# GpSimd side of the residual add: the instruction between the waits and the accumulating DMA, with a new one-column scratch tensor

A Trainium2 kernel in raw Bass, reviewed for correctness before it was run.

## The reference

~~~python
import numpy as np
import jax
import jax.numpy as jnp
def _softmax(x, axis=-1):
    return jax.nn.softmax(x, axis=axis)
def _gelu(x):
    return jax.nn.gelu(x, approximate=True)
def _silu(x):
    return jax.nn.silu(x)
def _sigmoid(x):
    return jax.nn.sigmoid(x)
def _layernorm(x, axis=-1, eps=1e-05):
    m = jnp.mean(x, axis=axis, keepdims=True)
    v = jnp.var(x, axis=axis, keepdims=True)
    return (x - m) / jnp.sqrt(v + eps)
def _scatter_add(tgt, idx, src, axis=0):
    return tgt.at[idx].add(src)
def _segment_sum(src, seg, n):
    return jax.ops.segment_sum(src, seg, n)
kernel_name = 'mk_sandwich_d1_jaxref_r4_c7c149'
def setup_inputs(seed: int=0):
    np.random.seed(seed)
    _w = jnp.asarray
    def _L0_attn_setup():
        import jax, jax.numpy as jnp
        import numpy as np
        D_MODEL = 256
        EXPAND = 2
        D_INNER = EXPAND * D_MODEL
        D_STATE = 16
        D_CONV = 4
        DT_RANK = D_INNER
        BATCH, SEQ = (2, 256)
        EPS = 1e-05
        def _rmsnorm(x, w):
            var = jnp.mean(jnp.square(x), axis=-1, keepdims=True)
            return x * jax.lax.rsqrt(var + EPS) * w
        def _forward(x, rms_w, W_in, conv_w, conv_b, W_x, W_dt, A_log, W_out):
            B, L, _ = x.shape
            residual = x
            xn = _rmsnorm(x, rms_w)
            xr = xn @ W_in
            xs, res = jnp.split(xr, 2, axis=-1)
            xc = jnp.transpose(xs, (0, 2, 1))
            xc = jnp.pad(xc, ((0, 0), (0, 0), (D_CONV - 1, 0)))
            xc = jax.lax.conv_general_dilated(xc, conv_w, window_strides=(1,), padding='VALID', dimension_numbers=('NCH', 'OIH', 'NCH'), feature_group_count=D_INNER)
            xc = xc + conv_b[None, :, None]
            xs = jax.nn.silu(jnp.transpose(xc, (0, 2, 1)))
            x_ssm = xs @ W_x
            dt, Bm, Cm = jnp.split(x_ssm, [D_INNER, D_INNER + D_STATE], axis=-1)
            dt = jax.nn.softplus(dt @ W_dt)
            A = -jnp.exp(A_log)
            A_disc = jnp.exp(A[None, None] * dt[..., None])
            Bx = dt[..., None] * Bm[:, :, None, :] * xs[..., None]
            def step(h, inp):
                Ad_t, Bx_t, C_t = inp
                h = Ad_t * h + Bx_t
                y = jnp.einsum('bdn,bn->bd', h, C_t)
                return (h, y)
            h0 = jnp.zeros((B, D_INNER, D_STATE), xs.dtype)
            _, ys = jax.lax.scan(step, h0, (jnp.transpose(A_disc, (1, 0, 2, 3)), jnp.transpose(Bx, (1, 0, 2, 3)), jnp.transpose(Cm, (1, 0, 2))))
            y = jnp.transpose(ys, (1, 0, 2))
            y = y * jax.nn.silu(res)
            out = y @ W_out
            return residual + out
        key = jax.random.key(seed)
        ks = jax.random.split(key, 9)
        s = 0.02
        return {'x': jax.random.normal(ks[0], (BATCH, SEQ, D_MODEL), jnp.float32), 'rms_w': jnp.ones((D_MODEL,), jnp.float32), 'W_in': jax.random.normal(ks[1], (D_MODEL, 2 * D_INNER), jnp.float32) * s, 'conv_w': jax.random.normal(ks[2], (D_INNER, 1, D_CONV), jnp.float32) * 0.2, 'conv_b': jax.random.normal(ks[3], (D_INNER,), jnp.float32) * 0.02, 'W_x': jax.random.normal(ks[4], (D_INNER, DT_RANK + 2 * D_STATE), jnp.float32) * s, 'W_dt': jax.random.normal(ks[5], (DT_RANK, D_INNER), jnp.float32) * s, 'A_log': jax.random.normal(ks[6], (D_INNER, D_STATE), jnp.float32), 'W_out': jax.random.normal(ks[7], (D_INNER, D_MODEL), jnp.float32) * s}
    _L0_attn_in = _L0_attn_setup()
    def _L0_ffn_setup():
        import jax, jax.numpy as jnp
        import numpy as np
        import math
        B, S, D = (4, 512, 256)
        E, DFF = (16, 512)
        CAP_FACTOR = 2.0
        ROUTER_HIDDEN = 128
        CAPACITY = int(math.ceil(S * CAP_FACTOR / E))
        key = jax.random.key(seed)
        ks = jax.random.split(key, 6)
        def uinit(k, shape, fan_in):
            bound = math.sqrt(3.0) * math.sqrt(1.0 / 3.0) / math.sqrt(fan_in)
            return jax.random.uniform(k, shape, jnp.float32, -bound, bound)
        return {'hidden_states': jax.random.normal(ks[0], (B, S, D), jnp.float32), 'router_w1': jax.random.normal(ks[1], (D, ROUTER_HIDDEN), jnp.float32) / math.sqrt(D), 'router_w2': jax.random.normal(ks[2], (ROUTER_HIDDEN, E), jnp.float32) / math.sqrt(ROUTER_HIDDEN), 'w1': uinit(ks[3], (E, D, DFF), D), 'w2': uinit(ks[4], (E, D, DFF), D), 'w3': uinit(ks[5], (E, DFF, D), DFF)}
    _L0_ffn_in = _L0_ffn_setup()
    _d = {'L0_attn_x': _L0_attn_in['x'], 'L0_attn_rms_w': _L0_attn_in['rms_w'], 'L0_attn_W_in': _L0_attn_in['W_in'], 'L0_attn_conv_w': _L0_attn_in['conv_w'], 'L0_attn_conv_b': _L0_attn_in['conv_b'], 'L0_attn_W_x': _L0_attn_in['W_x'], 'L0_attn_W_dt': _L0_attn_in['W_dt'], 'L0_attn_A_log': _L0_attn_in['A_log'], 'L0_attn_W_out': _L0_attn_in['W_out'], 'L0_ffn_router_w1': _L0_ffn_in['router_w1'], 'L0_ffn_router_w2': _L0_ffn_in['router_w2'], 'L0_ffn_w1': _L0_ffn_in['w1'], 'L0_ffn_w2': _L0_ffn_in['w2'], 'L0_ffn_w3': _L0_ffn_in['w3']}
    _x0 = _d['L0_attn_x']
    _d['L0_attn_x'] = jax.random.normal(jax.random.fold_in(jax.random.key(seed), 1), (2, 4096, 256), dtype=_x0.dtype)
    del _x0
    return _d
def reference(L0_attn_x, L0_attn_rms_w, L0_attn_W_in, L0_attn_conv_w, L0_attn_conv_b, L0_attn_W_x, L0_attn_W_dt, L0_attn_A_log, L0_attn_W_out, L0_ffn_router_w1, L0_ffn_router_w2, L0_ffn_w1, L0_ffn_w2, L0_ffn_w3):
    def _L0_attn_ref(x, rms_w, W_in, conv_w, conv_b, W_x, W_dt, A_log, W_out):
        import jax, jax.numpy as jnp
        import numpy as np
        D_MODEL = 256
        EXPAND = 2
        D_INNER = EXPAND * D_MODEL
        D_STATE = 16
        D_CONV = 4
        DT_RANK = D_INNER
        BATCH, SEQ = (2, 256)
        EPS = 1e-05
        def _rmsnorm(x, w):
            var = jnp.mean(jnp.square(x), axis=-1, keepdims=True)
            return x * jax.lax.rsqrt(var + EPS) * w
        def _forward(x, rms_w, W_in, conv_w, conv_b, W_x, W_dt, A_log, W_out):
            B, L, _ = x.shape
            residual = x
            xn = _rmsnorm(x, rms_w)
            xr = xn @ W_in
            xs, res = jnp.split(xr, 2, axis=-1)
            xc = jnp.transpose(xs, (0, 2, 1))
            xc = jnp.pad(xc, ((0, 0), (0, 0), (D_CONV - 1, 0)))
            xc = jax.lax.conv_general_dilated(xc, conv_w, window_strides=(1,), padding='VALID', dimension_numbers=('NCH', 'OIH', 'NCH'), feature_group_count=D_INNER)
            xc = xc + conv_b[None, :, None]
            xs = jax.nn.silu(jnp.transpose(xc, (0, 2, 1)))
            x_ssm = xs @ W_x
            dt, Bm, Cm = jnp.split(x_ssm, [D_INNER, D_INNER + D_STATE], axis=-1)
            dt = jax.nn.softplus(dt @ W_dt)
            A = -jnp.exp(A_log)
            A_disc = jnp.exp(A[None, None] * dt[..., None])
            Bx = dt[..., None] * Bm[:, :, None, :] * xs[..., None]
            def step(h, inp):
                Ad_t, Bx_t, C_t = inp
                h = Ad_t * h + Bx_t
                y = jnp.einsum('bdn,bn->bd', h, C_t)
                return (h, y)
            h0 = jnp.zeros((B, D_INNER, D_STATE), xs.dtype)
            _, ys = jax.lax.scan(step, h0, (jnp.transpose(A_disc, (1, 0, 2, 3)), jnp.transpose(Bx, (1, 0, 2, 3)), jnp.transpose(Cm, (1, 0, 2))))
            y = jnp.transpose(ys, (1, 0, 2))
            y = y * jax.nn.silu(res)
            out = y @ W_out
            return residual + out
        return _forward(x, rms_w, W_in, conv_w, conv_b, W_x, W_dt, A_log, W_out)
    def _L0_ffn_ref(hidden_states, router_w1, router_w2, w1, w2, w3):
        import jax, jax.numpy as jnp
        import numpy as np
        import math
        B, S, D = (4, 512, 256)
        E, DFF = (16, 512)
        CAP_FACTOR = 2.0
        ROUTER_HIDDEN = 128
        CAPACITY = int(math.ceil(S * CAP_FACTOR / E))
        b, s, d = hidden_states.shape
        e = w1.shape[0]
        cap = CAPACITY
        router_logits = jax.nn.silu(hidden_states @ router_w1) @ router_w2
        expert_probs = jax.nn.softmax(router_logits.transpose(0, 2, 1), axis=-1)
        expert_weights, token_indices = jax.lax.top_k(expert_probs, cap)
        expert_weights = expert_weights / (expert_weights.sum(-1, keepdims=True) + 1e-09)
        expert_inputs = jax.vmap(lambda h, i: h[i])(hidden_states, token_indices)
        gate = jax.nn.silu(jnp.einsum('becd,edf->becf', expert_inputs, w1))
        value = jnp.einsum('becd,edf->becf', expert_inputs, w2)
        expert_out = jnp.einsum('becf,efd->becd', gate * value, w3)
        weighted = expert_out * expert_weights[..., None]
        def combine(idx, vals):
            return jnp.zeros((s, d), vals.dtype).at[idx.reshape(-1)].add(vals.reshape(-1, d))
        output = jax.vmap(combine)(token_indices, weighted)
        return output
    x = L0_attn_x
    x = x + _layernorm(_L0_attn_ref(_layernorm(x, axis=-1), L0_attn_rms_w, L0_attn_W_in, L0_attn_conv_w, L0_attn_conv_b, L0_attn_W_x, L0_attn_W_dt, L0_attn_A_log, L0_attn_W_out), axis=-1)
    x = x + _layernorm(_L0_ffn_ref(_layernorm(x, axis=-1), L0_ffn_router_w1, L0_ffn_router_w2, L0_ffn_w1, L0_ffn_w2, L0_ffn_w3), axis=-1)
    return x
_drawn_inputs = setup_inputs
def setup_inputs(seed=0):
    import zlib
    import numpy as np
    out = dict(_drawn_inputs(seed))
    spreads = {'L0_attn_rms_w': (1.0, 0.6)}
    factors = {'L0_attn_W_in': 8.0,
     'L0_attn_conv_w': 8.0,
     'L0_attn_conv_b': 8.0,
     'L0_attn_W_x': 8.0,
     'L0_attn_W_dt': 8.0,
     'L0_attn_A_log': 8.0,
     'L0_attn_W_out': 8.0}
    for name, (base, spread) in spreads.items():
        noise = np.random.default_rng([zlib.crc32(name.encode()), seed]).standard_normal(out[name].shape)
        drawn = base * np.exp(spread * noise) if base else spread * noise
        out[name] = jnp.asarray(drawn.astype(out[name].dtype))
    for name, factor in factors.items():
        out[name] = (out[name] * factor).astype(out[name].dtype)
    return out
~~~

## The kernel before

This version passed the check below.

Parts that the change does not touch are left out, as marked.

~~~python
from contextlib import ExitStack
import concourse.bass as bass
from concourse import mybir
ALU = mybir.AluOpType
ACT = mybir.ActivationFunctionType
AX = mybir.AxisListType
F32 = mybir.dt.float32
U32 = mybir.dt.uint32
P = 128
T = 512
SUB = T // P
DM = 256
DI = 512
NS = 16
TAPS = 4
KC = DM // P
DC = DI // P
UNITS = 64
QUADS = UNITS // 4
EPS = 1e-5
ROUTER = 128
E = 16
DFF = 512
CAP = 64
FC = DFF // P
CW = DM + 4
R = 2 * E
SEGS = 4
TAKEN = -3.0e38
EXPERT = 2 * KC * DFF + FC * DM
RING, ROOM = 11, 8
FIRST_LOADED = 5
AHEAD = 2
HALO = TAPS - 1
XW = T + HALO
REP_DMAS = 16 * 16
BC_DMAS = 4 * 16
PREP = dict(
# ... lines 39 to 45 left out
FIRST_SLOT = PREP["pe_turn"][0]
POST = dict(
# ... lines 48 to 50 left out
HEAD_AT = 30
EARLY = (2, 3, 4, 5, 10, 11, 12, 16, 27, 28, 29, 30, 31, 32, 33, 44, 45, 46, 47, 48, 49, 50, 51, 52)
EARLY_TOKENS = 54
EARLY_EXP = 3
EARLY_LOAD, WEIGHTS_LOAD, EARLY_STORE, TABLE_STORE = 40, 3, 62, 30
SUM_AFTER = 10
GATED_AT = 9
VECTOR_QUADS = (0, 2, 4, 6, 8, 10, 12, 13, 14, 15)
POOL_QUADS = (1, 3, 5, 7, 9, 11)
NV, NP = len(VECTOR_QUADS), len(POOL_QUADS)
SPREADS = ((0, 0, 0, 15), (2, 1, 2, 14), (1, 0, 13, 12), (3, 0, 15, 13))
USES = ([("turn", k) for k in range(KC)] + [(name, m) for m in range(DC) for name in ("in", "xs")] + [("bc", 0)]
        + [("dt", c) for c in range(DC)])
NU = len(USES)
# ... lines 65 to 83 left out
    if isinstance(value, int) and value <= 0:
        return
    eng.wait_ge(sem, value)
def sandwich(nc, x, rms_w, W_in, conv_w, conv_b, W_x, W_dt, A_log, W_out, r_w1, r_w2, w1, w2, w3, out):
    B, S, _ = x.shape
    assert B == 2 and S % T == 0
    TILES = B * (S // T)
    xf = x.rearrange("b s d -> (b s) d")
    outf = out.rearrange("b s d -> (b s) d")
    late_s = S - T
    width = SEGS * CAP + T
    hid_dram = nc.dram_tensor("hidden_scratch", [B * S, 2 * DM], F32, kind="Internal").ap()
    acc_dram = nc.dram_tensor("combine_scratch", [B * S, CW], F32, kind="Internal").ap()
    lg_dram = nc.dram_tensor("logits_scratch", [B * E, S], F32, kind="Internal").ap()
    bc_dram = nc.dram_tensor("bc_scratch", [2, 2, 4, 4, T], F32, kind="Internal").ap()
    tab_dram = nc.dram_tensor("token_table", [R * width, 1], U32, kind="Internal").ap()
    with ExitStack() as whole:
        def sem(name):
            return whole.enter_context(nc.semaphore(name))
        def sb(name, shape, dt=F32):
            return whole.enter_context(nc.sbuf_tensor(name, shape, dt))
        ident = sb("ident", [P, P])
        mhalf = sb("mhalf", [P, 2 * SUB])
        sel = Selection()
        sel.segment = late_s // SEGS
        sel.width = width
        sel.room = sb("room", [P, ROOM * EXPERT])
        sel.xt = sb("xt", [P, SUB * DM])
        sel.lg = sel.xt[:, 0:sel.segment]
        sel.xnt = sb("xnt", [P, KC * T])
        sel.cand = sel.xnt[0:R, 0:width]
        sel.best = sb("best", [P, CAP])
        sel.place = sb("place", [P, CAP], U32)
        sel.placef = sb("placef", [P, CAP])
        sel.token = sb("token", [P, CAP], U32)
        sel.mass = sb("mass", [P, 1])
        sel.negm = sb("negm", [P, 1])
        sel.seg0 = sb("seg0", [P, 1])
        sel.second = sb("second", [P, 1])
        sel.first_row = sb("first_row", [P, 1])
        sel.ramp = sb("ramp", [R, R])
        sel.row_base = sb("row_base", [R, 1])
        sel.of_batch = sb("of_batch", [R, B])
        sel.pick = sb("pick", [R, E])
        sel.masses = sb("masses", [R, SEGS + 1])
        sel.d_wt = [sem(f"expert_loaded_{r}") for r in range(RING)]
        sel.d_cand, sel.d_mass, sel.d_last, sel.d_tab = (sem("candidates_loaded"), sem("masses_loaded"), sem("last_logits_loaded"),
                                                         sem("table_stored"))
        scan_layers(nc, sem, TILES, S, ident, mhalf, sel, xf, outf, rms_w, W_in, conv_w, conv_b, W_x, W_dt, A_log, W_out,
                    r_w1, r_w2, w1, w2, w3, hid_dram, acc_dram, lg_dram, bc_dram, tab_dram)
        experts(nc, sem, B, S, ident, mhalf, sel, outf, w1, w2, w3, hid_dram, acc_dram, tab_dram)
def scan_layers(nc, sem, TILES, S, ident, mhalf, sel, xf, outf, rms_w, W_in, conv_w, conv_b, W_x, W_dt, A_log, W_out,
                r_w1, r_w2, w1, w2, w3, hid_dram, acc_dram, lg_dram, bc_dram, tab_dram):
    with ExitStack() as ctx:
        def sb(name, shape, dt=F32):
            return ctx.enter_context(nc.sbuf_tensor(name, shape, dt))
        def ps(name, shape):
            return ctx.enter_context(nc.psum_tensor(name, shape, F32))
        pa = ps("pa", [P, 3, T])
        pb = ps("pb", [P, 2, T])
        py = ps("py", [P, T])
        pp = ps("pp", [P, T])
        po = ps("po", [P, T])
        w_in = sb("w_in", [P, KC, 2 * DI])
        w_conv = sb("w_conv", [P, DC, TAPS, P])
        cw = sb("cw", [P, DC, TAPS])
        w_dtx = sb("w_dtx", [P, DC, DI])
        w_bc = sb("w_bc", [P, DC, 2 * NS])
        w_out = sb("w_out", [P, DC, DM])
        rw1 = sb("rw1", [P, KC, ROUTER])
        rw2 = sb("rw2", [P, E])
        cb = sb("cb", [P, DC])
        rms = sb("rms", [P, KC])
        a_nat = sb("a_nat", [P, DC, NS])
        neg_a = sb("neg_a", [P, UNITS])
        blk = sb("blk", [P, 32])
        sel_b = sb("sel_b", [4 * NS, 4, P])
        zeros = sb("zeros", [P, CW])
        xt = sel.xt[:].rearrange("p (s d) -> p s d", s=SUB)
        xnt = sel.xnt[:].rearrange("p (k t) -> p k t", k=KC)
        xsp = sb("xsp", [P, 2, XW])
        xo = sb("xo", [P, SUB, DM])
        eps = sb("eps", [P, 2])
        st = sb("st", [P, SUB, 6])
        mv = sb("mv", [P, SUB, 2])
        var = sb("var", [P, 2 * SUB])
        rs = sb("rs", [P, 2 * SUB])
        mean = sb("mean", [P, SUB])
        nm = sb("nm", [P, SUB])
        pad = sb("pad", [P, 1], U32)
        r1 = sb("r1", [P, 2, SUB])
        halo = sb("halo", [P, 2, DC, HALO])
        xs = sb("xs", [P, DC, T])
        gate = sb("gate", [P, 2, DC, T])
        bc = sb("bc", [4 * NS, T])
        du = sb("du", [P, DC, 2, T])
        rep = sel.room[:, 16 * T:32 * T].rearrange("p (c j k t) -> p c j k t", c=2, j=4, k=2)
        b_rep = sb("b_rep", [P, 2, T])
        c_rep = sel.room[:, 40 * T:48 * T].rearrange("p (i g t) -> p i g t", i=2, g=4)
        bq = sel.room[:, 32 * T:40 * T].rearrange("p (q j t) -> p q j t", q=2, j=4)
        h = sel.room[:, 0:16 * T].rearrange("p (q j t) -> p q j t", q=4, j=4)
        carry = sb("carry", [P, 2, UNITS])
        z = sb("z", [P, SUB, DM])
        st2 = sb("st2", [P, SUB, 6])
        pad2 = sb("pad2", [P, 1], U32)
        mv2 = sb("mv2", [P, SUB, 2])
        var2 = sb("var2", [P, SUB])
        mean2 = sb("mean2", [P, SUB])
        rs2 = sb("rs2", [P, SUB])
        nm2 = sb("nm2", [P, SUB])
        late = sb("late", [P, DC * T])
        hid = late[:, 0:SUB * DM].rearrange("p (s d) -> p s d", s=SUB)
        ht = late[:, SUB * DM:].rearrange("p (k t) -> p k t", k=KC)
        logs = late[:].rearrange("p (c t) -> p c t", c=DC)
        wxs, wxt, wdt = h[:, 0], h[:, 1], h[:, 2]
        d_wx, d_win, d_conv, d_wdt, d_alog, d_wout, d_zero = (
            sem("w_x_loaded"), sem("w_in_loaded"), sem("conv_loaded"), sem("w_dt_loaded"), sem("a_log_loaded"),
            sem("w_out_loaded"), sem("zeros_stored"))
        s_id, s_const, s_sel, s_zero, s_win, s_nega = (
            sem("identity_step"), sem("constants_ready"), sem("selectors_step"), sem("zeros_ready"), sem("w_in_scaled"),
            sem("neg_a_step"))
        s_arow, s_wxt, s_wxc, s_wp, s_wpc = (sem("a_spread"), sem("w_x_transposed"), sem("w_x_copied"),
                                             sem("w_dtx_product"), sem("w_dtx_copied"))
        s_exp, s_scan, s_carry = sem("decay_ready"), sem("h_ready"), sem("carry_saved")
        s_bd, s_bp = sem("even_inputs_ready"), sem("odd_inputs_ready")
        s_hc, s_sum, s_gate = sem("hc_ready"), sem("y_summed"), sem("y_gated")
        d_x, s_st, s_pw, s_nm, s_xn = (sem("x_loaded"), sem("stats_step"), sem("rstd_ready"), sem("mean_scaled"),
                                       sem("x_normalised"))
        s_r1, s_halo = sem("r1_kept"), sem("halo_kept")
        s_pp, s_free = sem("prep_bank_full"), sem("prep_bank_free")
        s_xs, s_sg = sem("xs_ready"), sem("gate_ready")
        s_res, s_rese = sem("residual_product"), sem("residual_copied")
        d_bcs, d_crep, d_brep, s_brep = (sem("bc_stored"), sem("c_loaded"), sem("b_loaded"),
                                         [sem(f"b_spread_{n}") for n in range(len(SPREADS))])
        s_abs, s_sp, s_o1, s_ln, s_s, s_o2 = (sem("softplus_abs"), sem("softplus_exp"), sem("softplus_head"),
                                              sem("softplus_ln"), sem("softplus_sum"), sem("softplus_rest"))
        s_dt, s_u = sem("dt_ready"), sem("u_ready")
        d_rep = [sem(f"rep_loaded_{c}") for c in range(DC)]
        d_xo, s_wo, s_z, s_dp, s_pw2, s_nm2 = (sem("xo_loaded"), sem("out_product"), sem("z_ready"), sem("post_step"),
                                               sem("post_rstd"), sem("post_mean_scaled"))
        s_z2, s_x1, d_x1, s_hid, d_hid = (sem("z_normalised"), sem("x1_ready"), sem("x1_stored"), sem("hid_ready"),
                                          sem("hid_stored"))
        s_ht, s_hte, s_rh, s_raw, s_rs, s_w2, s_lg, d_lg = (
            sem("ht_bank"), sem("ht_copied"), sem("router_hidden"), sem("router_copied"), sem("router_silu"),
            sem("logits_bank"), sem("logits_ready"), sem("logits_stored"))
        s_pre, s_late, d_early, s_ks, s_negm, s_mass, s_seg, s_tok = (
            sem("selection_constant"), sem("late_tokens_ready"), sem("logits_loaded"), sem("selection_step"), sem("maximum_negated"),
            sem("mass_ready"), sem("candidates_ready"), sem("tokens_ready"))
        s_tok_step = sem("places_copied")
        late_f = xo[0:R, 0:2, :].rearrange("p s d -> p (s d)")
        late_u = xo[0:R, 2:4, :].rearrange("p s d -> p (s d)").bitcast(U32)
        table = tab_dram.rearrange("(r c) o -> r (c o)", c=sel.width)
        def rows(i, par):
            if isinstance(i, int):
                return par * S + (i // 2) * T
            return (i - par) * (T // 2) + par * S
        def all_steps(eng, run):
            run(0, 0, False, False, True, True, True)
            run(1, 1, False, True, True, True, True)
            with eng.Fori(0, (TILES - 4) // 2) as k:
                run(2 * k + 2, 0, True, True, True, True, True)
                run(2 * k + 3, 1, True, True, True, True, True)
            run(TILES - 2, 0, True, True, True, True, False)
            run(TILES - 1, 1, True, True, True, False, False)
            run(TILES, 0, True, True, False, False, False)
            run(TILES + 1, 1, True, False, False, False, False)
        with nc.Block() as block:
            @block.sync
            def _(sp):
                def settled(*values):
                    for value in values:
                        if not isinstance(value, int):
                            sp.compute_val(value)
                def load_x(i, par):
                    atleast(sp, s_pp, NU * (i - 1) + KC)
                    sp.dma_start(xt[:], xf[bass.ds(rows(i, par), T), :].rearrange("(s p) d -> p s d", p=P)).then_inc(d_x, 16)
                def load_xo(i, par):
                    atleast(sp, s_x1, 16 * i)
                    if isinstance(i, int) and i == 0:
                        sp.wait_ge(sel.d_tab, 16)
                    sp.dma_start(xo[:], xf[bass.ds(rows(i, par), T), :].rearrange("(s p) d -> p s d", p=P)).then_inc(d_xo, 16)
                def prep(t, i, par):
                    if t == PREP["store_bc"]:
                        sp.wait_ge(s_free, NU * i + use("bc") + 1)
                        sp.dma_start(bc_dram[par].rearrange("w g r t -> (w g r) t"), bc[32 * par:32 * par + 32, :]).then_inc(d_bcs, 16)
                    if t == PREP["load_c"]:
                        settled(16 * (i + 1), QUADS * (i - 1))
                        sp.wait_ge(d_bcs, 16 * (i + 1))
                        atleast(sp, s_hc, QUADS * (i - 1))
                        for r in range(4):
                            sp.dma_start(c_rep[32 * r:32 * r + 32, par],
                                         bc_dram[par, 1, :, r, :].unsqueeze(0).broadcast_to((32, 4, T))).then_inc(d_crep, 16)
                    if t == PREP["load_b"]:
                        atleast(sp, s_bp, NP * i)
                        for r in range(4):
                            sp.dma_start(b_rep[32 * r:32 * r + 32],
                                         bc_dram[par, 0, 1::2, r, :].unsqueeze(0).broadcast_to((32, 2, T))).then_inc(d_brep, 16)
                    for c in range(DC):
                        if t == PREP["rep"][c]:
                            ready = DC * i + c + 1
                            tile, quad = (i - 1, 4 * (c + 2) + 4) if c < 2 else (i, 4 * (c - 2) + 4)
                            used, even, odd = (UNITS * tile + 4 * quad, NV * tile + made_by(VECTOR_QUADS, quad),
                                               NP * tile + made_by(POOL_QUADS, quad))
                            settled(ready, used, even, odd)
                            sp.wait_ge(s_dt, ready)
                            sp.wait_ge(s_u, ready)
                            atleast(sp, s_exp, used)
                            atleast(sp, s_bd, even)
                            atleast(sp, s_bp, odd)
                            for r in range(4):
                                for j in range(4):
# ... lines 295 to 741 left out
            def _(v):
# ... lines 743 to 780 left out
                def post(t, j, par):
                    for half, at in enumerate(POST["dve_z"]):
                        if t == at:
# ... lines 784 to 789 left out
                            for s in (2 * half, 2 * half + 1):
                                ins = v.scalar_tensor_tensor(out=z[:, s, :], in0=xo[:, s, :], scalar=r1[:, par, s:s + 1],
                                                             in1=po[:, (s % 2) * DM:(s % 2 + 1) * DM], op0=ALU.mult,
                                                             op1=ALU.add)
                            ins.then_inc(s_z, 1)
# ... lines 795 to 803 left out
                def inputs(quad, i):
# ... lines 805 to 813 left out
                    v.tensor_tensor(bq[:, quad % 2], rep[:, c % 2, :, 1, :],
                                    pb[:, pb_bank, :].unsqueeze(1).broadcast_to((P, 4, T)), ALU.mult).then_inc(s_bd, 1)
                def scan(t, i, par):
                    quad = t // 4
# ... lines 818 to 826 left out
                    v.tensor_tensor_scan(h[:, quad % 4, t % 4, :], pa[:, decay_bank(t), :], bq[:, quad % 2, t % 4, :],
                                         carry[:, par, t:t + 1], ALU.mult, ALU.add).then_inc(s_scan, 1)
                def gated(c, i, par):
                    v.wait_ge(s_sum, QUADS * i + 4 * c + 4)
                    v.wait_ge(s_sg, i + 1)
                    v.tensor_tensor(gate[:, par, c, :], py[:], gate[:, par, c, :], ALU.mult).then_inc(s_gate, 1)
                def early(t):
                    if t in EARLY:
# ... lines 835 to 842 left out
                        if kind == 1:
                            v.wait_ge(s_ks, 2 * r + 1)
                            if r == 0:
                                v.tensor_scalar(sel.negm[:], sel.best[:, 0:1], -1.0, None, ALU.mult).then_inc(s_negm, 1)
                            found = v.max_index(sel.place[:, 8 * r:8 * r + 8], eight, sel.lg)
                            if r == CAP // 8 - 1:
# ... lines 849 to 858 left out
                def constants():
# ... lines 860 to 867 left out
                    v.wait_ge(s_pre, 1)
                    v.tensor_scalar(sel.first_row[:], sel.second[:], float(S), sel.seg0[:], ALU.mult, ALU.add)
                    v.tensor_scalar(late_f[:, 0:1], sel.second[0:R], float(S), float(S - T), ALU.mult, ALU.add).then_inc(s_pre, 1)
                    done = 2
                    for k in range((R - 1).bit_length()):
                        w = 2 ** k
                        v.wait_ge(s_pre, done)
                        v.tensor_scalar(sel.ramp[:, w:2 * w], sel.ramp[:, 0:w], float(w * sel.width), None, ALU.add).then_inc(s_pre, 1)
                        done += 1
                    for k in range((T - 1).bit_length()):
                        w = 2 ** k
                        v.wait_ge(s_pre, done)
                        v.tensor_scalar(late_f[:, w:2 * w], late_f[:, 0:w], float(w), None, ALU.add).then_inc(s_pre, 1)
                        done += 1
                    v.wait_ge(s_pre, done)
                    v.tensor_copy(late_u, late_f).then_inc(s_late, 1)
                    v.tensor_tensor(sel.ramp[:], sel.ramp[:], ident[0:R, 0:R], ALU.mult).then_inc(s_pre, 1)
                    v.wait_ge(s_pre, done + 1)
                    v.tensor_reduce(sel.row_base[:], sel.ramp[:], AX.X, ALU.add)
                def step(i, par, has_late, has_prev, has_cur, has_next, has_second):
                    for t in range(UNITS):
                        if has_cur:
                            scan(t, i, par)
                        if t % 4 == 1:
                            quad = t // 4 + 1
                            if quad < QUADS and has_cur and quad in VECTOR_QUADS:
                                inputs(quad, i)
                            elif quad == QUADS and has_next:
                                inputs(0, i + 1)
                        if has_cur:
                            prep(UNITS + t, i, par)
                        if has_next:
                            prep(t, i + 1, 1 - par)
                        if has_second:
                            prep(t - UNITS, i + 2, par)
                            head(t - HEAD_AT, i + 2)
                        if t == GATED_AT and has_prev:
                            gated(DC - 1, i - 1, 1 - par)
                        if t % 16 == GATED_AT and t > 16 and has_cur:
                            gated(t // 16 - 1, i, par)
                        if has_prev:
                            post(t, i - 1, 1 - par)
                        if has_prev and not has_cur:
                            early(t)
                v.memset(mhalf[:], -0.5).then_inc(s_const, 1)
                v.memset(eps[:, 0:1], EPS)
                v.memset(eps[:, 1:2], EPS * EPS)
                v.memset(halo[:], 0.0).then_inc(s_const, 1)
                for t in range(UNITS - HEAD_AT):
                    head(t, 0)
                v.memset(zeros[:], 0.0).then_inc(s_zero, 1)
                v.memset(carry[:], 0.0).then_inc(s_const, 1)
                v.wait_ge(d_win, 32)
                for k in range(KC):
                    ins = v.tensor_scalar(w_in[:, k, :], w_in[:, k, :], rms[:, k:k + 1], None, ALU.mult)
                ins.then_inc(s_win, 1)
                v.wait_ge(d_conv, 32)
                v.wait_ge(s_id, 3)
                for c in range(DC):
                    for tap in range(TAPS):
                        ins = v.tensor_scalar(w_conv[:, c, tap, :], ident[:], cw[:, c, tap:tap + 1], None, ALU.mult)
                ins.then_inc(s_win, 1)
                v.wait_ge(s_id, 3)
                v.tensor_reduce(blk[:], ident[:].rearrange("p (k r) -> p r k", r=32), AX.X, ALU.add).then_inc(s_sel, 1)
                for g in range(4):
                    for b in range(2):
                        ins = v.tensor_copy(sel_b[32 * b:32 * b + 32, g, :].rearrange("p (r d) -> p r d", r=4),
                                            ident[32 * b:32 * b + 32, 32 * b + 4 * g:32 * b + 4 * g + 4].unsqueeze(2)
                                            .broadcast_to((2 * NS, 4, 32)))
                ins.then_inc(s_sel, 1)
                constants()
                for t in range(FIRST_SLOT, UNITS):
                    prep(t, 0, 0)
                    prep(t - UNITS, 1, 1)
                    head(t - HEAD_AT, 1)
                v.wait_ge(s_const, 3)
                inputs(0, 0)
                all_steps(v, step)
            @block.gpsimd
            def _(pool):
                def head(t, i):
                    if t == 3:
                        pool.wait_ge(s_st, 3 * i + 3)
                        atleast(pool, s_xn, i)
                        atleast(pool, s_r1, i)
                        pool.tensor_tensor(rs[:], var[:], mhalf[:], ALU.pow).then_inc(s_pw, 1)
                        pool.wait_ge(s_pw, i + 1)
                        pool.tensor_tensor(nm[:], mean[:], rs[:, SUB:], ALU.mult).then_inc(s_nm, 1)
                def prep(t, i, par):
                    for c in range(DC):
                        if t == PREP["u"][c]:
                            pool.wait_ge(s_dt, DC * i + c + 1)
                            pool.wait_ge(s_xs, i + 1)
                            pool.tensor_tensor(du[:, c, 1, :], du[:, c, 0, :], xs[:, c, :], ALU.mult).then_inc(s_u, 1)
                def post(t, j, par):
                    for n, at in enumerate(POST["pow"]):
                        if t == at:
                            pool.wait_ge(s_dp, 6 * j + 3 * n + 3)
                            if n == 0:
                                atleast(pool, s_hid, j)
                            else:
                                pool.wait_ge(s_z2, j + 1)
                            pool.tensor_tensor(rs2[:], var2[:], mhalf[:, 0:SUB], ALU.pow).then_inc(s_pw2, 1)
                            pool.wait_ge(s_pw2, 2 * j + n + 1)
                            pool.tensor_tensor(nm2[:], mean2[:], rs2[:], ALU.mult).then_inc(s_nm2, 1)
                    if t == POST["x1"]:
                        pool.wait_ge(s_z2, j + 1)
                        pool.wait_ge(d_xo, 16 * (j + 1))
                        pool.nop()
                        pool.dma_start(z[:], xo[:], accum_op=ALU.add).then_inc(s_x1, 16)
                def inputs(quad, i):
                    c, g = quad // 4, quad % 4
                    if g == 1:
                        pool.wait_ge(d_rep[c], REP_DMAS * (i + 1))
                    if quad == 1:
                        pool.wait_ge(d_brep, BC_DMAS * (i + 1))
                    atleast(pool, s_scan, UNITS * i + 4 * quad - 4)
                    pool.tensor_tensor(bq[:, 1], rep[:, c % 2, :, 1, :],
                                       b_rep[:, g // 2, :].unsqueeze(1).broadcast_to((P, 4, T)), ALU.mult).then_inc(s_bp, 1)
                def states(quad, i, par):
                    if quad == 0:
                        pool.wait_ge(d_crep, BC_DMAS * (i + 1))
                    pool.wait_ge(s_carry, QUADS * i + quad + 1)
                    pool.tensor_tensor(h[:, quad % 4], h[:, quad % 4],
                                       c_rep[:, par, quad % 4, :].unsqueeze(1).broadcast_to((P, 4, T)), ALU.mult).then_inc(s_hc, 1)
                def step(i, par, has_late, has_prev, has_cur, has_next, has_second):
                    for t in range(UNITS):
                        if t % 8 == 0 and t // 4 + 1 in POOL_QUADS and has_cur:
                            inputs(t // 4 + 1, i)
                        if t == 0 and has_prev:
                            states(QUADS - 1, i - 1, 1 - par)
                        elif t % 4 == 0 and t > 0 and has_cur:
                            states(t // 4 - 1, i, par)
                        if has_late:
                            post(UNITS + t, i - 2, par)
                        if has_cur:
                            prep(UNITS + t, i, par)
                        if has_next:
                            prep(t, i + 1, 1 - par)
                        if has_second:
                            prep(t - UNITS, i + 2, par)
                            head(t - HEAD_AT, i + 2)
                        if has_prev:
                            post(t, i - 1, 1 - par)
                pool.memset(ident[:], 1.0).then_inc(s_id, 1)
                pool.wait_ge(s_id, 1)
                pool.affine_select(out=ident[:], in_=ident[:], compare_op=ALU.is_equal, fill=0.0, base=0,
                                   pattern=[[-1, P]], channel_multiplier=1).then_inc(s_id, 2)
                pool.wait_ge(s_const, 2)
                for t in range(UNITS - HEAD_AT):
                    head(t, 0)
                for t in range(FIRST_SLOT, UNITS):
                    prep(t, 0, 0)
                    prep(t - UNITS, 1, 1)
                    head(t - HEAD_AT, 1)
                all_steps(pool, step)
def experts(nc, sem, B, S, ident, mhalf, sel, outf, w1, w2, w3, hid_dram, acc_dram, tab_dram):
    GROUPS = ((0, 5), (5, 10), (10, 13), (13, 16))
    HALF = 10
    LOOK = 6
    def group(e):
        return sum(e >= stop for _, stop in GROUPS)
    with ExitStack() as ctx:
        def sb(name, shape, dt=F32):
            return ctx.enter_context(nc.sbuf_tensor(name, shape, dt))
        def ps(name, shape):
            return ctx.enter_context(nc.psum_tensor(name, shape, F32))
        cand = sel.cand
        tops = sb("tops", [R, SEGS])
        vals = sb("vals", [R, CAP])
        ids = sb("ids", [R, CAP], U32)
        idf = sb("idf", [R, CAP])
        small = sb("small", [R, 8])
        spread = sb("spread", [R, 2, B * CAP])
        entry = sb("entry", [P, E], U32)
        rowid = sb("rowid", [P, E], U32)
        weight = sb("weight", [P, E])
        more = sb("more", [P, RING - ROOM, EXPERT])
        taken = sb("taken", [P, E, 2 * DM])
        tT = sb("tT", [P, 2, KC, P])
        act1 = sb("act1", [P, 2, DFF])
        comb = sb("comb", [P, E, CW])
        rowf = sb("rowf", [P, E])
        above = sb("above", [P, E])
        loser = sb("loser", [P, E])
        dest = sb("dest", [P, E], U32)
        fst = sb("fst", [P, E, 6])
        fmv = sb("fmv", [P, E, 2])
        fvar = sb("fvar", [P, E])
        frs = sb("frs", [P, E])
        fnm = sb("fnm", [P, E])
        pt = ps("pt", [P, 512])
        pg = ps("pg", [P, 2, DFF])
        pv = ps("pv", [P, 2, DFF])
        pY = ps("pY", [P, 2, 512])
        s_k, s_top, s_tail, s_rows, s_kx, s_places, s_weights, s_kt, s_pos = (
            sem("ranking_step"), sem("maximum_ready"), sem("tail_exp"), sem("values_ready"), sem("ranking_exp"),
            sem("places_spread"), sem("weights_spread"), sem("entries_bank"), sem("entries_ready"))
        d_id = [sem(f"rowid_loaded_{r}") for r in range(4)]
        d_tk = [sem(f"taken_loaded_{r}") for r in range(8)]
        s_tr, s_tc, s_g, s_v = sem("taken_transposed"), sem("taken_copied"), sem("gate_product"), sem("value_product")
        s_sl, s_m, s_o, s_y = sem("gate_silu"), sem("gated_value"), sem("expert_product"), sem("expert_ready")
        d_add, d_fin = sem("combined"), sem("final_stored")
        d_cb = [sem(f"combined_loaded_{g}") for g in range(len(GROUPS))]
        s_bit, s_lose, s_dest = sem("bits_step"), sem("losers_step"), sem("dest_ready")
        s_f, s_fv, s_fp, s_fn, s_fa, s_fo = (sem("final_stats_step"), sem("final_variance"), sem("final_pow"), sem("final_mean"),
                                             sem("final_normalised"), sem("final_sum"))
        def weights(e):
            at = e % RING
            flat = sel.room[:, at * EXPERT:(at + 1) * EXPERT] if at < ROOM else more[:, at - ROOM, :]
            return expert_views(flat)
        with nc.Block() as block:
            @block.sync
            def _(sp):
# ... lines 1082 to 1087 left out
            def _(v):
# ... lines 1089 to 1096 left out
                for r in range(CAP // 8):
                    eight = vals[:, 8 * r:8 * r + 8]
                    link(v.max(eight, cand))
                    if r == 0:
                        v.tensor_scalar(small[:, 0:1], vals[:, 0:1], -1.0, None, ALU.mult).then_inc(s_top, 1)
                    found = v.max_index(ids[:, 8 * r:8 * r + 8], eight, cand)
                    if r == CAP // 8 - 1:
# ... lines 1104 to 1110 left out
                for b in range(B):
                    ins = v.tensor_scalar(spread[:, 0, b * CAP:(b + 1) * CAP], idf[:], sel.row_base[:], sel.of_batch[:, b:b + 1],
                                          ALU.add, ALU.mult)
                ins.then_inc(s_places, 1)
                v.wait_ge(s_kt, 1)
                v.tensor_copy(entry[:], pg[:, 0, 0:E]).then_inc(s_pos, 1)
                v.wait_ge(s_kx, 2)
                v.wait_ge(sel.d_mass, 16 * SEGS)
                link(v.tensor_tensor(sel.masses[:, 0:SEGS], sel.masses[:, 0:SEGS], tops[:], ALU.mult))
                link(v.tensor_reduce(small[:, 1:2], sel.masses[:], AX.X, ALU.add))
                link(v.reciprocal(small[:, 2:3], small[:, 1:2]))
                link(v.tensor_scalar(vals[:], vals[:], small[:, 2:3], None, ALU.mult))
                link(v.tensor_reduce(small[:, 4:5], vals[:], AX.X, ALU.add))
                link(v.tensor_scalar(small[:, 4:5], small[:, 4:5], 1e-9, None, ALU.add))
                link(v.reciprocal(small[:, 5:6], small[:, 4:5]))
                for b in range(B):
                    ins = v.tensor_scalar(spread[:, 1, b * CAP:(b + 1) * CAP], vals[:], small[:, 5:6],
                                          sel.of_batch[:, b:b + 1], ALU.mult, ALU.mult)
                ins.then_inc(s_weights, 1)
                v.wait_ge(s_kt, 2)
# ... lines 1131 to 1137 left out
                def statistics(g):
# ... lines 1139 to 1153 left out
                    v.scalar_tensor_tensor(out=dest[:, first:stop], in0=loser[:, first:stop], scalar=float(2 * B * S),
                                           in1=rowf[:, first:stop], op0=ALU.mult, op1=ALU.add).then_inc(s_dest, 1)
                def mean(g):
                    first, stop = GROUPS[g]
                    v.wait_ge(s_fp, g + 1)
                    v.scalar_tensor_tensor(out=fnm[:, first:stop], in0=fmv[:, first:stop, 0], scalar=-1.0,
                                           in1=frs[:, first:stop], op0=ALU.mult, op1=ALU.mult).then_inc(s_fn, 1)
                def total(g):
                    for e in range(*GROUPS[g]):
                        v.wait_ge(s_fa, e + 1)
                        v.tensor_tensor(comb[:, e, 0:DM], comb[:, e, 0:DM], taken[:, e, DM:], ALU.add).then_inc(s_fo, 1)
                for e in range(E):
                    v.wait_ge(s_sl, e + 1)
                    v.wait_ge(s_v, e + 1)
                    v.tensor_tensor(act1[:, e % 2, :], act1[:, e % 2, :], pv[:, e % 2, :], ALU.mult).then_inc(s_m, 1)
                    if e == 14:
                        statistics(0)
# ... lines 1171 to 1317 left out
_INS = ['L0_attn_x', 'L0_attn_rms_w', 'L0_attn_W_in', 'L0_attn_conv_w', 'L0_attn_conv_b', 'L0_attn_W_x', 'L0_attn_W_dt',
        'L0_attn_A_log', 'L0_attn_W_out', 'L0_ffn_router_w1', 'L0_ffn_router_w2', 'L0_ffn_w1', 'L0_ffn_w2', 'L0_ffn_w3']
def kernel(**inputs):
# ... lines 1321 to 1326 left out
    for name in _INS:
        a = _np.ascontiguousarray(inputs[name])
        arrays[f"in_{name}_dram"] = a
        args.append(nc.dram_tensor(f"in_{name}_dram", a.shape, _mybir.dt.from_np(a.dtype), kind="ExternalInput").ap())
    out = nc.dram_tensor("out_dram", inputs['L0_attn_x'].shape, _mybir.dt.float32, kind="ExternalOutput").ap()
# ... lines 1332 to 1335 left out
~~~

## The change

On the Pool queue, each tile's residual sum is an accumulating DMA that adds `xo` onto `z` once `z` is normalised and `xo` has been loaded. The change replaces the sequencer-only `nop` between those waits and the DMA with a tiny real engine instruction, a one-column multiply on its own scratch tensor `pad3`. The waits are then followed by an instruction that goes through the Pool datapath before the DMA is issued. The scratch result is not used, so the arithmetic of the layer is meant to stay the same.

~~~diff
--- before.py
+++ after.py
@@ -185,8 +185,9 @@
         carry = sb("carry", [P, 2, UNITS])
         z = sb("z", [P, SUB, DM])
         st2 = sb("st2", [P, SUB, 6])
         pad2 = sb("pad2", [P, 1], U32)
+        pad3 = sb("pad3", [P, 1])
         mv2 = sb("mv2", [P, SUB, 2])
         var2 = sb("var2", [P, SUB])
         mean2 = sb("mean2", [P, SUB])
         rs2 = sb("rs2", [P, SUB])
@@ -972,9 +973,9 @@
                             pool.tensor_tensor(nm2[:], mean2[:], rs2[:], ALU.mult).then_inc(s_nm2, 1)
                     if t == POST["x1"]:
                         pool.wait_ge(s_z2, j + 1)
                         pool.wait_ge(d_xo, 16 * (j + 1))
-                        pool.nop()
+                        pool.tensor_tensor(pad3[:], pad3[:], pad3[:], ALU.mult)
                         pool.dma_start(z[:], xo[:], accum_op=ALU.add).then_inc(s_x1, 16)
                 def inputs(quad, i):
                     c, g = quad // 4, quad % 4
                     if g == 1:
~~~

## The check

The check is the build for the chip, then a run in the instruction-level simulator with its race detector on. The run must end, and the outputs must be finite and agree with the reference within bounds. The ways it can end:

A. it passes
B. a data race: two accesses to the same memory (SBUF, PSUM or DRAM) that nothing orders, a PSUM bank conflict among them
C. a semaphore race: a wait that different increments can meet, or an increment or clear that is not ordered with a wait and can change what the wait sees
D. deadlock or hang: instructions wait on each other for ever, whether the build finds the cycle, the simulator stops, or the run times out
E. NaN or inf turns up in an output or on the way
F. wrong values: finite, but they differ from the reference by more than the check allows
G. a read of memory that was never written or still holds another tile's data, or an access out of bounds
H. the build refuses the kernel: no space, an operand or instruction that the hardware rules do not allow, or a check of the builder such as low-precision accumulation
I. the chip stops the program with an error

## The review, before the run

**The scratch operand (least trust).** The new line is `pool.tensor_tensor(pad3[:], pad3[:], pad3[:], ALU.mult)`. It reads `pad3` twice before it writes it. The only other mention of `pad3` in the diff is its allocation, `pad3 = sb("pad3", [P, 1])`. No memset, DMA or copy fills it, and the left-out lines are unchanged, so they cannot name a new tensor.

`sb` in `scan_layers` defaults to F32, so these are 128 float values. The allocation comes after the long-lived tensors in `whole` and before the `experts` context, so no earlier tensor left data in those bytes. The simulator holds NaN there.

At tile 0 the instruction computes NaN × NaN = NaN and writes it back. Each of the 16 tiles (2 × 4096 / 512) repeats this, and the value can never become finite. `pad` and `pad2` are U32, where such a bit pattern is not a float NaN. `pad3` is F32 and goes through a float multiply.

**Does the NaN spread?** Nothing reads `pad3` except this instruction. The DMA is still `pool.dma_start(z[:], xo[:], accum_op=ALU.add)`, and neither operand overlaps the scratch. The final output would therefore be right. The fault shows only if the run checks operands or results of intermediate instructions, which is likely for a check that wants finite values along the way. It could be reported as a NaN or as a read of unwritten memory.

**Order of the residual add.** `pool.wait_ge(s_z2, j + 1)` and `pool.wait_ge(d_xo, 16 * (j + 1))` still precede the DMA on the same queue. The multiply does not touch `z` or `xo`. If the waits ride on the next instruction, they now ride on a Pool engine instruction instead of a `nop`. The software DMA follows it in Pool order, so a race here is unlikely.

**`pad3` across tiles.** Trip j writes it and trip j+1 reads and rewrites it on the same engine with no semaphore of its own. Between the two come Pool instructions whose increments Pool itself waits for, such as `pool.wait_ge(s_pw2, 2 * j + n + 1)` after the `pow`. Completion of the later instruction covers the earlier one, as the kernel already assumes for loops that increment only on the last `ins`. Each Q7 core also works on its own 16 partitions of `pad3`, so the GPSIMD reference's cross-core stale-read hazard does not apply.

**Semaphore counts.** The multiply carries no increment, and neither did the `nop`. `s_x1` still rises by 16 per tile from the DMA, matching `atleast(sp, s_x1, 16 * i)`. No wait changes, so no new deadlock appears.

**Space.** The long-lived tensors take about 108,308 bytes per partition and those of `scan_layers` about 102,768, or 211,076 in total. The Trainium skill's SBUF page gives about 208 KiB usable, which is 212,992 bytes. Four bytes, or 32 with padding, still fit, although the margin is small.

**Legality.** Both inputs and the output are SBUF, F32 and [128, 1] with the same start partition. Pool may run an elementwise multiply, and in-place operands with equal patterns are used elsewhere. No PSUM is involved.

**Timing.** Pool gains one short instruction per tile. All consumers wait on semaphores, so correctness does not depend on it.

**Numerics.** `z`, `x1` and everything after them are unchanged.

The remaining suspicion is not closed by any line: the first execution consumes a float scratch that nothing wrote. A `memset` of `pad3` ordered before the loop, or a write-only instruction in its place, would close it.

Chances: A 16, B 5, C 1, D 1, E 46, F 1, G 28, H 2, I 0.

Forecast: E.

## The result

The version read memory that it had not written, or went out of bounds.

~~~text
RuntimeError: Attempt to read data for sbuf tensor pad3 (id: 61) accessed memory that's uninitialized
~~~

## The repair

A later version passed the same check. Against the failing version:

~~~diff
--- before.py
+++ after.py
@@ -968,19 +968,19 @@
                                 atleast(pool, s_hid, j)
                             else:
                                 pool.wait_ge(s_z2, j + 1)
                             pool.tensor_tensor(rs2[:], var2[:], mhalf[:, 0:SUB], ALU.pow).then_inc(s_pw2, 1)
                             pool.wait_ge(s_pw2, 2 * j + n + 1)
                             pool.tensor_tensor(nm2[:], mean2[:], rs2[:], ALU.mult).then_inc(s_nm2, 1)
                     if t == POST["x1"]:
                         pool.wait_ge(s_z2, j + 1)
                         pool.wait_ge(d_xo, 16 * (j + 1))
-                        pool.tensor_tensor(pad3[:], pad3[:], pad3[:], ALU.mult)
+                        pool.tensor_tensor(pad3[:], mhalf[:, 0:1], mhalf[:, 0:1], ALU.mult)
                         pool.dma_start(z[:], xo[:], accum_op=ALU.add).then_inc(s_x1, 16)
                 def inputs(quad, i):
                     c, g = quad // 4, quad % 4
                     if g == 1:
                         pool.wait_ge(d_rep[c], REP_DMAS * (i + 1))
                     if quad == 1:
                         pool.wait_ge(d_brep, BC_DMAS * (i + 1))
                     atleast(pool, s_scan, UNITS * i + 4 * quad - 4)
                     pool.tensor_tensor(bq[:, 1], rep[:, c % 2, :, 1, :],
~~~

## Why

The fault is in one line of the Pool queue's `post`:

`pool.tensor_tensor(pad3[:], pad3[:], pad3[:], ALU.mult)`

Both inputs and the output are the same tensor, so the instruction reads `pad3` before it has written anything there. The only other line of the change that names the tensor is `pad3 = sb("pad3", [P, 1])`, which allocates it and writes nothing. The tensor is new in this change, so no line of the earlier version fills it either.

The order of events is short:

1. The branch `if t == POST["x1"]` is first taken for tile `j = 0`. The value of `POST["x1"]` is left out above, so the call of `step` in which this happens cannot be counted out.
2. The two waits before it, `pool.wait_ge(s_z2, j + 1)` and `pool.wait_ge(d_xo, 16 * (j + 1))`, concern `z` and `xo`. Neither says anything about `pad3`.
3. The multiply reads `pad3`. No byte of `pad3` has been written, and the simulator refuses the read: "Attempt to read data for sbuf tensor pad3 (id: 61) accessed memory that's uninitialized".

The refusal is of the read itself, and the report speaks of uninitialised memory rather than of a value. The run therefore ended with no NaN result reported. Reading `pad3` at `j = 0` is enough, because nothing could have written it earlier.

The repair changes one line:

`pool.tensor_tensor(pad3[:], mhalf[:, 0:1], mhalf[:, 0:1], ALU.mult)`

`pad3` is now only written. The inputs come from `mhalf`, allocated as `[P, 2 * SUB]`, so the slice `0:1` has the `[P, 1]` shape of `pad3`. It is filled by `v.memset(mhalf[:], -0.5).then_inc(s_const, 1)` on the Vector queue. Pool passes `pool.wait_ge(s_const, 2)` before its first `head`, and so before any `post`. By the lines shown, the value 2 needs that memset's increment and the one on the `halo` memset, so the inputs are written and ordered. Pool already reads `mhalf` under the same wait, in the `ALU.pow` instructions of `head` and `post`.

This cures the fault and does not merely silence the check: no unwritten byte is read any more, and the product is a finite 0.25. The allocation of `pad3` stays as it was and was not itself at fault. The waits, the accumulating DMA and its increment on `s_x1` are the same in the failing and the passing version, so they have nothing to do with the failure.

A `memset` of `pad3` ordered before the loop would also give the multiply a written operand (not run).

The evidence does not settle whether a real engine instruction is of any use at this place, because the version with `pool.nop()` passed too. It also does not show whether the simulator would have objected to NaN in a discarded scratch value, since the run stopped before that.

## On a chip

By the code, the layer's result would not be harmed: the multiply would work on whatever bytes lay in `pad3`, and no other line shown reads `pad3`, so the product goes nowhere. This rests on the code alone; no chip run is shown.

## The review in hindsight

The review found the cause: it quoted the multiply, saw that it "reads `pad3` twice before it writes it", and noted that only the allocation names the tensor. It then chose another letter, E at 46 against G at 28.

The step that went wrong is "At tile 0 the instruction computes NaN × NaN = NaN and writes it back." It assumed that the unwritten operand would be fetched without complaint and that the first objection would be to a value. The review itself wrote that the fault "could be reported as a NaN or as a read of unwritten memory" and did not ask which comes first. The printed report refuses the read of `pad3` itself, so here the check for unwritten memory acted before any objection to a value.

The code also pointed that way. A check for unwritten reads had two unwritten operands in the first execution.

Its account of the waits, the `s_x1` counts and the unchanged arithmetic agrees with the repaired version passing. The memset cure it named remains not run.

## What to carry to other kernels

When an instruction is added only for its place in a queue, check its inputs as strictly as those of real work: each needs a writer and a wait or an explicit drain that orders it, even if the result is thrown away. A fresh scratch tensor may serve as the output of such an instruction but, for a Pool elementwise instruction such as this multiply, not as its input; take the inputs from a constant the same engine has already waited for. When an SBUF operand of a Pool elementwise instruction such as this multiply was never written, expect this simulator's refusal at the read, before any result is computed from it.
